# A change to a kernel

A Trainium2 kernel in Tile for eight cores. Each change is traced through the code before it is run; then its result is given, and at the end why.

## The inputs

From the reference program:

~~~python
kernel_name = 'mk_seq_preln_d1_jaxref_r4_6215c9'
~~~

The reference program's inputs, by name, type and shape, before any split over the cores:

~~~text
L0_attn_x: bfloat16 [8, 1024, 256]
L0_attn_in_proj_w: bfloat16 [1024, 256]
L0_attn_conv_w: bfloat16 [512, 512, 4]
L0_attn_conv_b: bfloat16 [512]
L0_attn_dt_w: bfloat16 [512, 512]
L0_attn_dt_b: bfloat16 [512]
L0_attn_A_log: bfloat16 [512, 16]
L0_attn_D: bfloat16 [512]
L0_attn_B_w: bfloat16 [16, 512]
L0_attn_C_w: bfloat16 [16, 512]
L0_attn_out_w: bfloat16 [256, 512]
L0_ffn_gate_w: bfloat16 [8, 256]
L0_ffn_w_gate: bfloat16 [8, 256, 352]
L0_ffn_w_up: bfloat16 [8, 256, 352]
L0_ffn_w_down: bfloat16 [8, 352, 256]
L0_ffn_sw_gate: bfloat16 [256, 352]
L0_ffn_sw_up: bfloat16 [256, 352]
L0_ffn_sw_down: bfloat16 [352, 256]
L0_ffn_shared_gate_w: bfloat16 [1, 256]
~~~

## The kernel

This version passes the check below.

~~~python
from contextlib import ExitStack, nullcontext
from concourse import mybir
from concourse.masks import make_identity
OP = mybir.AluOpType
ACT = mybir.ActivationFunctionType
BF = mybir.dt.bfloat16
F32 = mybir.dt.float32
C8 = ("core_a", "core_b", "hbm")
GROUPS = [list(range(8))]
T, DM, DI, NS = 1024, 256, 512, 16
YS = 4
MANUAL = {mybir.EngineType.Activation, mybir.EngineType.DVE, mybir.EngineType.PE}
SIZES = (384, 384, 256)
STARTS = (0, 384, 768)
NCH = len(SIZES)
LM = max(SIZES)
E, I = 8, 352
ITS = [(0, 128), (128, 128), (256, 96)]
EPS_A, EPS_B = 1.078125, 9.275972843170166e-07
EXPM5 = 0.006737946999085467
def input_shard_spec():
    return {"L0_attn_x": (C8, None, None), "L0_attn_conv_w": (C8, None, None)}
def kernel(tc, ins, outs):
    nc = tc.nc
    V, S, G, PE, SP = nc.vector, nc.scalar, nc.gpsimd, nc.tensor, nc.sync
    g = {k.split("_", 1)[1]: v for k, v in ins.items()}
    x_d = g["attn_x"]
    with ExitStack() as st:
        const = st.enter_context(tc.sbuf_pool(name="const", bufs=1))
        chk = st.enter_context(tc.sbuf_pool(name="chk", bufs=2))
        ring = st.enter_context(tc.sbuf_pool(name="ring", bufs=4))
        wk = st.enter_context(tc.sbuf_pool(name="wk", bufs=2))
        sm = st.enter_context(tc.sbuf_pool(name="sm", bufs=2))
        ident = const.tile([128, 128], BF, name="ident")
        make_identity(nc, ident[:])
        load_cm = tc.sbuf_pool(name="load", bufs=1)
        load = load_cm.__enter__()
        ps0_cm = tc.psum_pool(name="ps0", bufs=8)
        ps0 = ps0_cm.__enter__()
        def pst(shape, dt=F32):
            return ps0.tile(list(shape), dt, name="ps0_t", tag="ps0_t")
        cw = load.tile([64, DI * 4], BF, name="cw")
        SP.dma_start(out=cw[:], in_=g["attn_conv_w"][:, :, :].rearrange("o i k -> o (i k)"))
        ipx = load.tile([128, 4, DM], BF, name="ipx")
        SP.dma_start(out=ipx[:], in_=g["attn_in_proj_w"][0:DI, :].rearrange("(a p) c -> p a c", p=128))
        xs = const.tile([128, 8, DM], BF, name="xs")
        SP.dma_start(out=xs[:], in_=x_d[0, :, :].rearrange("(a p) c -> p a c", p=128))
        ipz = load.tile([128, 4, DM], BF, name="ipz")
        SP.dma_start(out=ipz[:], in_=g["attn_in_proj_w"][DI:2 * DI, :].rearrange("(a p) c -> p a c", p=128))
        dtw = load.tile([128, 4, DI], BF, name="dtw")
        SP.dma_start(out=dtw[:], in_=g["attn_dt_w"][:, :].rearrange("(a p) i -> p a i", p=128))
        bcw = load.tile([32, DI], BF, name="bcw")
        SP.dma_start(out=bcw[0:16, :], in_=g["attn_B_w"][:, :])
        SP.dma_start(out=bcw[16:32, :], in_=g["attn_C_w"][:, :])
        alog = load.tile([128, 4, NS], BF, name="alog")
        SP.dma_start(out=alog[:], in_=g["attn_A_log"][:, :].rearrange("(a p) n -> p a n", p=128))
        small = load.tile([128, 3, 4], BF, name="small")
        with nc.allow_non_contiguous_dma("per-channel vectors"):
            for k, nm in enumerate(("attn_conv_b", "attn_dt_b", "attn_D")):
                SP.dma_start(out=small[:, k, :], in_=g[nm][:].rearrange("(a p) -> p a", p=128))
        ow = const.tile([128, 2, DI], BF, name="ow")
        SP.dma_start(out=ow[:], in_=g["attn_out_w"][:, :].rearrange("(a p) i -> p a i", p=128))
        gw = const.tile([9, DM], BF, name="gw")
        SP.dma_start(out=gw[0:8, :], in_=g["ffn_gate_w"][:, :])
        SP.dma_start(out=gw[8:9, :], in_=g["ffn_shared_gate_w"][:, :])
        last_act, manual, last_pow = [None], [False], [None]
        def act(*args, **kw):
            if manual[0]:
                S.activation(*args, **kw)
                return
            with tc.issue_after(last_act[0]) if last_act[0] is not None else nullcontext():
                i = S.activation(*args, **kw)
            last_act[0] = i.ins if hasattr(i, "ins") else i
        mhalf = const.tile([128, 8], F32, name="mhalf")
        V.memset(mhalf[:], -0.5)
        pre = load.tile([128, 1], F32, name="pre")
        act(pre[:], mhalf[:, 0:1], ACT.Silu)
        zer = const.tile([1, 128], BF, name="zer")
        V.memset(zer[:], 0.0)
        NBM = LM // 64
        duT = [const.tile([128, NBM, 128], BF, name=f"duT{i}") for i in range(6)]
        Bd = [const.tile([128, NBM, NS, 64], BF, name=f"Bd{i}") for i in range(2)]
        for t_ in duT:
            V.memset(t_[64:128, :, :], 0.0)
        eps = const.tile([1, 2, 384], BF, name="eps")
        V.memset(eps[:, 0, :], EPS_A)
        V.memset(eps[:, 1, :], EPS_B)
        xnT = const.tile([128, 2, 3 + T], BF, name="xnT")
        V.memset(xnT[:, :, 0:3], 0.0)
        hl = const.tile([128, 4, NS], BF, name="hl")
        zs = const.tile([128, 4, T], BF, name="zs")
        def bd_pad(i, after):
            with tc.issue_after(after):
                G.memset(Bd[i][64:128, :, :, :], 0.0)
            SP.dma_start(out=Bd[i][64:65, :, :, :].rearrange("p a b c -> p (a b c)").rearrange("p (x y) -> p x y", y=384),
                        in_=eps[:, 1, :].unsqueeze(1).to_broadcast([1, 16, 384]))
        for i in range(6):
            SP.dma_start(out=duT[i][64:65, :, :].rearrange("p a c -> p (a c)").rearrange("p (x y) -> p x y", y=384),
                        in_=eps[:, 0, :].unsqueeze(1).to_broadcast([1, 2, 384]))
        def ln_stats(mv, src):
            stt = sm.tile([128, 6], F32, name="stt")
            V.bn_stats(stt[:], src)
            V.bn_aggr(mv, stt[:])
        def ln_rstd(mv, n):
            rs = sm.tile([128, n], F32, name="rs", padded_shape=[128, 8])
            ve = sm.tile([128, n], F32, name="ve", padded_shape=[128, 8])
            V.tensor_scalar(ve[:], mv[:, 0:n, 1], 1e-5, None, OP.add)
            pw_i = G.tensor_tensor(rs[:], ve[:], mhalf[:, 0:n], OP.pow)
            last_pow[0] = pw_i.ins if hasattr(pw_i, "ins") else pw_i
            return rs
        smf = const.tile([128, 3, 4], F32, name="smf")
        wcv = const.tile([128, 8, DI], BF, name="wcv")
        bcT = const.tile([128, 4, 32], BF, name="bcT")
        dtT = const.tile([128, 4, DI], BF, name="dtT")
        def conv(c, o, u, ps_):
            for _ in conv_steps(c, o, u, ps_, 8, now):
                pass
        def now(lag, fn):
            fn()
        def conv_steps(c, o, u, ps_, per, later):
            t0, L = STARTS[c], SIZES[c]
            pu = ps_((128, L))
            for n in range(8):
                k, cc_ = n // 2, n % 2
                PE.matmul(pu[:], lhsT=wcv[:, cc_ * 4 + k, o * 128:(o + 1) * 128], rhs=xnT[:, cc_, t0 + k:t0 + k + L],
                          start=(n == 0), stop=(n == 7))
                if n % per == per - 1 and n < 7:
                    yield
            later(1, lambda: S.activation(u[:, o, :], pu[:], ACT.Identity, bias=smf[:, 0, o:o + 1]))
            yield
        def new_u(c):
            return chk.tile([128, 4, SIZES[c]], BF, name=f"u{c}", bufs=1)
        man = tc.manual_schedule(engines=MANUAL)
        man.__enter__()
        manual[0] = True
        warm = pst((128, 128))
        for _ in range(28):
            PE.matmul(warm[:], lhsT=ident[:], rhs=ident[:], start=True, stop=True)
        mv1 = const.tile([128, 8, 2], F32, name="mv1")
        rs1 = []
        def stats(lo, hi):
            for tt in range(lo, hi):
                stt = sm.tile([128, 6], F32, name="stt")
                V.bn_stats(stt[:], xs[:, tt, :])
                V.bn_aggr(mv1[:, tt, :], stt[:])
            rs1.append(ln_rstd(mv1[:, lo:hi, :], hi - lo))
        xns = {}
        def normed(tt):
            xns[tt] = wk.tile([128, DM], BF, name="xn", bufs=3)
            V.tensor_scalar(xns[tt][:], xs[:, tt, :], mv1[:, tt, 0:1], rs1[tt // 4][:, tt % 4:tt % 4 + 1], OP.subtract, OP.mult)
        def to_xnT(tt):
            pt = pst((128, 2, 128), BF)
            for cc_ in range(2):
                PE.transpose(pt[:, cc_, :], xns[tt][:, cc_ * 128:(cc_ + 1) * 128], ident[:])
            S.copy(xnT[:, :, tt * 128 + 3:tt * 128 + 131], pt[:])
        stats(0, 4)
        stats(4, 8)
        cwT = load.tile([128, 4, 4, 64], BF, name="cwT")
        for k in range(4):
            p0 = pst((128, 4, 64), BF)
            for ib in range(4):
                PE.transpose(p0[:, ib, :], cw[:].rearrange("o (i k) -> o i k", k=4)[:, ib * 128:(ib + 1) * 128, k], ident[0:64, 0:64])
            S.copy(cwT[:, k, :, :], p0[:])
        mine = load.tile([128, 8, 64], BF, name="mine")
        for c in range(2):
            p1 = pst((128, 4, 64))
            for k in range(4):
                for ib in range(4):
                    PE.matmul(p1[:, k, :], lhsT=ipx[:, ib, c * 128:(c + 1) * 128], rhs=cwT[:, k, ib, :],
                              start=(ib == 0), stop=(ib == 3))
            S.copy(mine[:, c * 4:c * 4 + 4, :], p1[:])
        wcr = wcv[:].rearrange("p k (r o) -> p k r o", o=64)
        with tc.collective(replica_groups=GROUPS, shared_outs=[wcr], sems=1) as cc:
            (recv,) = cc.sems
            n_ = cc.remote_dma_broadcast_einops(wcr, mine[:], remote_sem=recv, repeat="R p k o -> S p k R o")
            cc.wait_inc(recv, n_, acquire=[wcr])
        bd_pad(0, last_pow[0])
        for tt in range(4):
            normed(tt)
        zT = const.tile([128, 2, DI], BF, name="zT")
        for c in range(2):
            p4 = pst((128, DI), BF)
            for a in range(4):
                PE.transpose(p4[:, a * 128:(a + 1) * 128], ipz[:, a, c * 128:(c + 1) * 128], ident[:])
            V.tensor_copy(zT[:, c, :], p4[:])
        for tt in range(4):
            to_xnT(tt)
        for tt in range(4, 8):
            normed(tt)
        for tt in range(4, 8):
            to_xnT(tt)
        def zproj(lo, n, o, al, cp):
            pz = al((128, n))
            for cc_ in range(2):
                PE.matmul(pz[:], lhsT=zT[:, cc_, o * 128:(o + 1) * 128], rhs=xnT[:, cc_, 3 + lo:3 + lo + n],
                          start=(cc_ == 0), stop=(cc_ == 1))
            cp(1, lambda: S.activation(zs[:, o, lo:lo + n], pz[:], ACT.Silu))
        for o in range(4):
            zproj(0, SIZES[0], o, pst, now)
        for ib in range(4):
            p2 = pst((128, DI), BF)
            for a in range(4):
                PE.transpose(p2[:, a * 128:(a + 1) * 128], dtw[:, a, ib * 128:(ib + 1) * 128], ident[:])
            V.tensor_copy(dtT[:, ib, :], p2[:])
        p5 = pst((128, 4, 32), BF)
        for ib in range(4):
            PE.transpose(p5[:, ib, :], bcw[:, ib * 128:(ib + 1) * 128], ident[0:32, 0:32])
        V.tensor_copy(bcT[:], p5[:])
        V.tensor_copy(smf[:], small[:])
        hdtb = const.tile([128, 4], F32, name="hdtb")
        V.tensor_scalar(hdtb[:], smf[:, 1, :], 0.5, None, OP.mult)
        An = const.tile([128, 4, NS], F32, name="An")
        act(An[:], alog[:], ACT.Exp)
        mx = load.tile([128, 1], F32, name="mx")
        V.tensor_reduce(mx[:], An[:].rearrange("p a n -> p (a n)"), mybir.AxisListType.X, OP.max)
        big = load.tile([128, 2], BF, name="big")
        V.memset(big[:, 1:2], 1.0)
        V.tensor_scalar(big[:, 0:1], mx[:], 5.0, None, OP.is_gt)
        V.tensor_scalar(An[:], An[:], -0.5, None, OP.mult)
        u0 = new_u(0)
        conv(0, 0, u0, pst)
        conv(0, 1, u0, pst)
        pf = pst((1, 1))
        PE.matmul(pf[:], lhsT=big[:, 0:1], rhs=big[:, 1:2], start=True, stop=True)
        flag = const.tile([1, 1], mybir.dt.int32, name="flag")
        V.tensor_scalar(flag[:], pf[:], 0.5, None, OP.is_gt)
        clip_on = nc.values_load(flag[0:1, 0:1], engines=(mybir.EngineType.DVE,), min_val=0, max_val=1)
        dD = const.tile([128, 4, 128], BF, name="dD")
        for a in range(4):
            V.tensor_scalar(dD[:, a, :], ident[:], smf[:, 2, a:a + 1], None, OP.mult)
        conv(0, 2, u0, pst)
        conv(0, 3, u0, pst)
        owT = const.tile([128, 4, DM], BF, name="owT")
        gT = const.tile([128, 2, 9], BF, name="gT")
        ps0_cm.__exit__(None, None, None)
        psw = st.enter_context(tc.psum_pool(name="psw", bufs=3, reuse_waits="tile"))
        psb = st.enter_context(tc.psum_pool(name="psb", bufs=2, reuse_waits="tile"))
        psy = st.enter_context(tc.psum_pool(name="psy", bufs=1, reuse_waits="tile"))
        pso = st.enter_context(tc.psum_pool(name="pso", bufs=1, reuse_waits="tile"))
        c_d = nc.dram_tensor("c_scr", [NCH, 16, LM], BF)
        w_d = nc.dram_tensor("w_scr", [NCH, 9, LM], BF)
        def ps(shape, dt=F32):
            return psw.tile(list(shape), dt, name="psm_t", tag="psm_t", bufs=2)
        def psa(shape, dt=F32):
            return psw.tile(list(shape), dt, name="psa_t", tag="psa_t", bufs=1)
        class Steps:
            def __init__(self):
                self.t, self.q = 0, []
            def later(self, lag, fn):
                self.q.append((self.t + lag, fn))
            def tick(self):
                self.t += 1
                due = [f for w, f in self.q if w <= self.t]
                self.q = [(w, f) for w, f in self.q if w > self.t]
                for f in due:
                    f()
        chunks = [dict(Cb={}, dt={}) for _ in range(NCH)]
        def load_c(c, q):
            L = SIZES[c]
            t = chk.tile([128, 4, L], BF, name=f"cb{q}", bufs=1, padded_shape=[128, 4, LM])
            SP.dma_start(out=t[:], in_=c_d[c, q * 4:q * 4 + 4, 0:L].unsqueeze(0).to_broadcast([128, 4, L]))
            chunks[c]["Cb"][q] = t
        def mk_bd(c, n0, nn, eng):
            NB = SIZES[c] // 64
            btk = chunks[c]["btk"]
            eng.tensor_tensor(Bd[c % 2][0:64, 0:NB, n0:n0 + nn, :],
                              btk[:, :, n0:n0 + nn].unsqueeze(3).to_broadcast([64, NB, nn, 64]),
                              ident[0:64, 0:64].unsqueeze(1).unsqueeze(1).to_broadcast([64, NB, nn, 64]), OP.mult)
        def mk_dt(c, o, later, lag=1):
            d, L = chunks[c], SIZES[c]
            NB = L // 64
            u = d["u"]
            pd = psa((128, L))
            for k in range(4):
                PE.matmul(pd[:], lhsT=dtT[:, k, o * 128:(o + 1) * 128], rhs=u[:, k, :], start=(k == 0), stop=(k == 3))
            def tanh():
                th = wk.tile([128, L], F32, name="th", padded_shape=[128, LM])
                S.activation(th[:], pd[:], ACT.Tanh, bias=hdtb[:, o:o + 1], scale=0.5)
                def mul():
                    dt = chk.tile([128, L], F32, name="dt", bufs=5, padded_shape=[128, LM])
                    d["dt"][o] = dt
                    V.tensor_scalar(dt[:], th[:], 2e-4 - 1.0, 1.0, OP.max, OP.add)
                    du = wk.tile([128, L], BF, name="du", padded_shape=[128, LM])
                    V.scalar_tensor_tensor(du[:], dt[:], 2.0, u[:, o, :], OP.min, OP.mult)
                    def tr():
                        pt = psa((64, NB, 128), BF)
                        for tb in range(NB):
                            PE.transpose(pt[:, tb, :], du[:, tb * 64:(tb + 1) * 64], ident[:])
                        if c == 0 and o == 0:
                            V.tensor_copy(duT[0][0:64, 0:NB, :], pt[:])
                        else:
                            later(lag, lambda: S.copy(duT[(c * 4 + o) % 6][0:64, 0:NB, :], pt[:]))
                    if c == 0 and o == 0:
                        d["tr0"] = tr
                    else:
                        later(lag, tr)
                later(2 * lag, mul)
            later(lag, tanh)
        def mk_b(c, later, al=None):
            d, L = chunks[c], SIZES[c]
            NB, u = L // 64, d["u"]
            pbt = (al or psa)((64, NB, NS))
            for tb in range(NB):
                for k in range(4):
                    PE.matmul(pbt[:, tb, :], lhsT=u[:, k, tb * 64:(tb + 1) * 64], rhs=bcT[:, k, 0:16], start=(k == 0), stop=(k == 3))
            def ev():
                d["btk"] = wk.tile([64, NB, NS], BF, name="btk", padded_shape=[64, NBM, NS])
                V.tensor_scalar(d["btk"][:], pbt[:], 0.5, None, OP.mult)
            later(1, ev)
        def mk_c(c, later, al=None):
            d, L = chunks[c], SIZES[c]
            pb = (al or psa)((16, L))
            for k in range(4):
                PE.matmul(pb[:], lhsT=bcT[:, k, 16:32], rhs=d["u"][:, k, :], start=(k == 0), stop=(k == 3))
            def ev():
                bcs = wk.tile([16, L], BF, name="bcs", padded_shape=[16, LM])
                S.copy(bcs[:], pb[:])
                SP.dma_start(out=c_d[c, :, 0:L], in_=bcs[:])
            later(1, ev)
        def phase_conv(c, per):
            chunks[c]["u"] = new_u(c)
            for o in range(4):
                yield from conv_steps(c, o, chunks[c]["u"], ps, per, later)
                yield
        def phase_dt(c, gap):
            mk_b(c, later)
            yield
            yield
            mk_c(c, later)
            yield
            yield
            for i in range(max(16, 3 * gap + 1)):
                if i < 16:
                    mk_bd(c, i, 1, G)
                if i % gap == 0 and i // gap < 4:
                    mk_dt(c, i // gap, later)
                yield
        def first():
            for o in range(1, 4):
                mk_dt(0, o, later)
                for _ in range(5):
                    yield
                if o == 1:
                    bd_pad(1, last_pow[0])
            for _ in range(18):
                yield
            for ib in range(0, 4, 2):
                p4 = ps((128, 2, 2, 128), BF)
                for i in range(2):
                    for a in range(2):
                        PE.transpose(p4[:, i, a, :], ow[:, a, (ib + i) * 128:(ib + i + 1) * 128], ident[:])
                later(2, lambda p4=p4, ib=ib: V.tensor_copy(owT[:, ib:ib + 2, :], p4[:].rearrange("p i a b -> p i (a b)")))
                yield
                yield
            p6 = ps((128, 2, 16), BF)
            for c in range(2):
                PE.transpose(p6[:, c, 0:9], gw[:, c * 128:(c + 1) * 128], ident[0:9, 0:9])
            later(2, lambda: V.tensor_copy(gT[:], p6[:, :, 0:9]))
            for _ in range(16):
                yield
            burst[0] = True
            for o in range(4):
                for lo in (SIZES[0], SIZES[0] + (T - SIZES[0]) // 2):
                    zproj(lo, (T - SIZES[0]) // 2, o, ps, later)
                    yield
            burst[0] = False
        a_t, py_t, burst, n_exp, bcp = {}, {}, [False], [0], []
        def exp_one():
            c, i = divmod(n_exp[0], 64)
            if c >= NCH:
                return
            o, n = divmod(i, 16)
            L = SIZES[c]
            k = n_exp[0] // 8
            if i % 8 == 0:
                a_t[k] = ring.tile([128, 8, L], BF, name="a", bufs=4, padded_shape=[128, 8, LM])
            act(a_t[k][:, n % 8, :], chunks[c]["dt"][o][:], ACT.Exp, scale=An[:, o, n:n + 1])
            n_exp[0] += 1
        def exp_ok():
            c, i = divmod(n_exp[0], 64)
            return c < NCH and i // 16 in chunks[c]["dt"]
        h_t, pb_t = {}, {}
        def emit_b(gi):
            c, i = divmod(gi, 64)
            if c >= NCH:
                return
            o, n = divmod(i, 16)
            L = SIZES[c]
            with tc.high_priority(offset=400):
                pb = psb.tile([128, L], F32, name="pb", padded_shape=[128, 512])
                for tb in range(L // 64):
                    PE.matmul(pb[:, tb * 64:(tb + 1) * 64], lhsT=duT[(c * 4 + o) % 6][:, tb, :], rhs=Bd[c % 2][:, tb, n, :],
                              start=True, stop=True)
            pb_t[gi] = pb
        def scan_one(c, i):
            o, n = divmod(i, 16)
            q = n // 4
            L = SIZES[c]
            if n % 4 == 0:
                h_t[c, o, q] = ring.tile([128, 4, L], BF, name="h", bufs=7, padded_shape=[128, 4, LM])
            h = h_t[c, o, q]
            a = a_t[c * 8 + i // 8]
            if i % 8 == 0:
                with tc.If(clip_on != 0):
                    V.tensor_scalar(a[:], a[:], EXPM5, None, OP.max)
            V.tensor_tensor_scan(h[:, n % 4, :], a[:, n % 8, :], pb_t.pop(c * 64 + i)[:],
                                 0.0 if c == 0 else hl[:, o, n:n + 1], op0=OP.mult, op1=OP.add)
            if n % 4 == 3:
                if c < NCH - 1:
                    G.tensor_copy(hl[:, o, q * 4:q * 4 + 4], h[:, :, L - 1])
                late = o == 3 and q >= 2
                (V if late else G).tensor_tensor(h[:], h[:], chunks[c]["Cb"][q][:], OP.mult)
        def y_mm(c, o, n):
            d = chunks[c]
            L = SIZES[c]
            h = h_t[c, o, n // 4]
            if n == 0:
                py_t[0] = psy.tile([128, L], F32, name="py", padded_shape=[128, 512])
                PE.matmul(py_t[0][:], lhsT=dD[:, o, :], rhs=d["u"][:, o, :], start=True, stop=False)
            py = py_t[0]
            PE.matmul(py[:], lhsT=ident[:], rhs=h[:, n % 4, :], start=False, stop=(n == 15))
            if n == 15:
                if o == 0:
                    d["yg"] = chk.tile([128, 4, L], BF, name="yg", bufs=1, padded_shape=[128, 4, LM])
                later(2, lambda: V.tensor_tensor(d["yg"][:, o, :], py[:], zs[:, o, STARTS[c]:STARTS[c] + L], OP.mult))
        y_at = {}
        for c in range(NCH):
            for o in range(4):
                for n in range(16):
                    e = o * 16 + n // 4 * 4 + 3
                    lag = (4, 3, 3)[c]
                    w = e + 4 * lag - 3 + n % 4
                    if o == 3:
                        w = (64 + n // 4, (60 + n // 2) if n < 8 else 62 + n // 4, {48: 60, 52: 61, 56: 62, 60: 64}[e - 3])[c]
                    y_at.setdefault(c * 64 + w, []).append((c, o, n))
        main = Steps()
        later = main.later
        def scan(c, gens):
            for i in range(64):
                gi = c * 64 + i
                main.tick()
                for s0, g_ in gens:
                    if i >= s0:
                        next(g_, None)
                for key in y_at.pop(gi, ()):
                    y_mm(*key)
                cnt = 0
                while not burst[0] and exp_ok() and cnt < (2 if n_exp[0] - gi < (10 if gi < 32 else 22) else 1) and n_exp[0] < 8 * (gi // 8 + 4):
                    exp_one()
                    cnt += 1
                scan_one(c, i)
                emit_b(gi + 2)
                if c + 1 < NCH and i >= 48 and i % 4 == 3:
                    load_c(c + 1, (i - 48) // 4)
            for _, g_ in gens:
                for _ in g_:
                    main.tick()
        def keep_warm(k):
            t = pso.tile([128, 4, DM], F32, name="pos")
            for _ in range(k):
                PE.matmul(t[:, 0:2, :], lhsT=ident[:], rhs=wcv[:, 0, :].rearrange("p (a b) -> p a b", a=2), start=True, stop=True)
        pre_o = {}
        def early_oproj(c):
            for tt in range(SIZES[c] // 128):
                pre_o[tt] = (psa, ps)[tt % 2]((128, DM))
                for k in range(3):
                    PE.matmul(pre_o[tt][:], lhsT=chunks[c]["yg"][:, k, tt * 128:(tt + 1) * 128], rhs=owT[:, k, :],
                              start=(k == 0), stop=False)
        def moe(c):
            d = chunks[c]
            L = SIZES[c]
            TT, T0 = L // 128, STARTS[c] // 128
            last = c == NCH - 1
            bc = bcp[0]
            def go(n=1):
                for _ in range(n):
                    yield
            x1 = bc.tile([128, TT, DM], F32, name="x1", padded_shape=[128, LM // 128, DM])
            x2T = bc.tile([128, 2, L], BF, name="x2T", padded_shape=[128, 2, LM])
            wT = bc.tile([9, L], BF, name="wT", padded_shape=[9, LM])
            mv = sm.tile([128, 8, 2], F32, name="mv")
            for tt in range(TT):
                def oproj(tt=tt):
                    po = pre_o[tt] if last else ps((128, DM))
                    for k in range(3 if last else 0, 4):
                        PE.matmul(po[:], lhsT=d["yg"][:, k, tt * 128:(tt + 1) * 128], rhs=owT[:, k, :],
                                  start=(k == 0), stop=(k == 3))
                    later(1, lambda: V.tensor_tensor(x1[:, tt, :], po[:], xs[:, T0 + tt, :], OP.add))
                    later(2, lambda: ln_stats(mv[:, tt, :], x1[:, tt, :]))
                oproj()
                if not last:
                    yield from go()
            if last:
                keep_warm(8)
            yield from go()
            yield from go()
            rs = ln_rstd(mv, TT)
            yield from go(4)
            for tt in range(TT):
                def norm(tt=tt):
                    x2 = wk.tile([128, DM], BF, name="xn", bufs=3)
                    V.tensor_scalar(x2[:], x1[:, tt, :], mv[:, tt, 0:1], rs[:, tt:tt + 1], OP.subtract, OP.mult)
                    def tr():
                        pt = ps((128, 2, 128), BF)
                        for cc_ in range(2):
                            PE.transpose(pt[:, cc_, :], x2[:, cc_ * 128:(cc_ + 1) * 128], ident[:])
                        later(1, lambda: S.copy(x2T[:, :, tt * 128:(tt + 1) * 128], pt[:]))
                    later(1, tr)
                norm()
                yield from go()
            sl, wts, xes = {}, {}, {}
            def psbt(shape):
                return psb.tile(list(shape), F32, name="pb", padded_shape=[128, 512])
            def weights(e):
                if e >= 9:
                    return
                wg = bc.tile([128, 2, I], BF, name="wg", bufs=3)
                wu = bc.tile([128, 2, I], BF, name="wu", bufs=4)
                wd = bc.tile([128, 3, DM], BF, name="wd", bufs=3)
                sg_, su_, sd_ = ((g["ffn_w_gate"][e, :, :], g["ffn_w_up"][e, :, :], g["ffn_w_down"][e, :, :]) if e < 8 else
                                 (g["ffn_sw_gate"][:, :], g["ffn_sw_up"][:, :], g["ffn_sw_down"][:, :]))
                SP.dma_start(out=wg[:], in_=sg_.rearrange("(c p) i -> p c i", p=128))
                SP.dma_start(out=wu[:], in_=su_.rearrange("(c p) i -> p c i", p=128))
                SP.dma_start(out=wd[:, 0:2, :], in_=sd_[0:256, :].rearrange("(k p) h -> p k h", p=128))
                SP.dma_start(out=wd[0:96, 2, :], in_=sd_[256:352, :])
                wts[e] = (wg, wu, wd)
            def gate(e, it, lag=1, al=None):
                o, sz = ITS[it]
                if it == 0:
                    weights(e)
                pg = (al or (psa if c and it == 0 else ps))((128, L))
                for cc_ in range(2):
                    PE.matmul(pg[0:sz, :], lhsT=wts[e][0][:, cc_, o:o + sz], rhs=x2T[:, cc_, :], start=(cc_ == 0), stop=(cc_ == 1))
                def silu():
                    sl[e, it] = bc.tile([128, L], BF, name="sl", bufs=10, padded_shape=[128, LM])
                    act(sl[e, it][0:sz, :], pg[0:sz, :], ACT.Silu)
                later(lag, silu)
            def mk_xe(e):
                if e >= 9:
                    return
                xe = bc.tile([128, 2, L], BF, name="xe", bufs=3, padded_shape=[128, 2, LM])
                xes[e] = xe
                if last:
                    pwb = psy.tile([128, L], F32, name="py", padded_shape=[128, 512])
                    PE.matmul(pwb[:], lhsT=ident[0:9, e:e + 1].to_broadcast([9, 128]), rhs=wT[:], start=True, stop=True)
                    later(1, lambda: V.tensor_tensor(xe[:], x2T[:], pwb[:].unsqueeze(1).to_broadcast([128, 2, L]), OP.mult))
                else:
                    (V if e < 3 else G).tensor_tensor(xe[:], x2T[:], wb[:, e, :].unsqueeze(1).to_broadcast([128, 2, L]), OP.mult)
            def ups(e, it):
                wu, wd = wts[e][1:]
                o, sz = ITS[it]
                pu = psb.tile([128, L], F32, name="pb", padded_shape=[128, 512]) if last else ps((128, L))
                for cc_ in range(2):
                    PE.matmul(pu[0:sz, :], lhsT=wu[:, cc_, o:o + sz], rhs=xes[e][:, cc_, :], start=(cc_ == 0), stop=(cc_ == 1))
                def mul():
                    av = bc.tile([128, L], BF, name="av", bufs=4, padded_shape=[128, LM])
                    V.tensor_tensor(av[0:sz, :], sl[e, it][0:sz, :], pu[0:sz, :], OP.mult)
                    def down():
                        for tt in range(TT):
                            PE.matmul(pos[:, tt, :], lhsT=av[0:sz, tt * 128:(tt + 1) * 128], rhs=wd[0:sz, it, :],
                                      start=False, stop=(e == 8 and it == 2), skip_group_check=True)
                    later(1, down)
                later(1, mul)
            yield from go(2)
            pl = ps((128, TT, 9))
            for tt in range(TT):
                for cc_ in range(2):
                    PE.matmul(pl[:, tt, :], lhsT=x2T[:, cc_, tt * 128:(tt + 1) * 128], rhs=gT[:, cc_, :],
                              start=(cc_ == 0), stop=(cc_ == 1))
            if last:
                gate(0, 0, 6)
                gate(0, 1, 6)
                gate(0, 2, 6, psbt)
                gate(1, 0, 6, psbt)
                pos = pso.tile([128, 4, DM], F32, name="pos")
                PE.matmul(pos[:, 0:2, :], lhsT=zer[:], rhs=wcv[0:1, 0, :].rearrange("p (a b) -> p a b", a=2),
                          start=True, stop=False, skip_group_check=True)
            yield from go()
            lg = sm.tile([128, TT, 9], F32, name="lg", padded_shape=[128, 4, 9])
            V.tensor_copy(lg[:], pl[:])
            m8 = sm.tile([128, TT, 8], F32, name="m8", padded_shape=[128, 4, 8])
            for tt in range(TT):
                V.max(m8[:, tt, :], lg[:, tt, 0:8])
            we = sm.tile([128, TT, 9], F32, name="we", padded_shape=[128, 4, 9])
            V.memset(we[:, :, 8:9], 1.0)
            V.tensor_tensor(we[:, :, 0:8], lg[:, :, 0:8], m8[:, :, 1:2].to_broadcast([128, TT, 8]), OP.is_ge)
            su = sm.tile([128, TT], F32, name="su", padded_shape=[128, 4])
            V.tensor_tensor(su[:], m8[:, :, 0], m8[:, :, 1], OP.add)
            lm = sm.tile([128, TT, 9], F32, name="lm", padded_shape=[128, 4, 9])
            V.tensor_scalar(lm[:, :, 8:9], lg[:, :, 8:9], 0.5, None, OP.mult)
            V.scalar_tensor_tensor(lm[:, :, 0:8], su[:].unsqueeze(2).to_broadcast([128, TT, 8]), -0.5, lg[:, :, 0:8],
                                   OP.mult, OP.add)
            yield from go(1)
            S.activation(lm[:], lm[:], ACT.Tanh)
            yield from go()
            V.tensor_scalar(lm[:], lm[:], 0.5, 0.5, OP.mult, OP.add)
            w9 = sm.tile([128, TT, 9], BF, name="w9", padded_shape=[128, 4, 9])
            V.tensor_tensor(w9[:], lm[:], we[:], OP.mult)
            yield from go()
            pw = ps((9, TT, 128), BF)
            for tt in range(TT):
                PE.transpose(pw[:, tt, :], w9[:, tt, :], ident[:])
            yield from go()
            (V.tensor_copy if last else S.copy)(wT[:], pw[:].rearrange("p a b -> p (a b)"))
            if not last:
                SP.dma_start(out=w_d[c, :, 0:L], in_=wT[:])
                wb = bc.tile([128, 9, L], BF, name="wb", padded_shape=[128, 9, LM])
                SP.dma_start(out=wb[:], in_=w_d[c, :, 0:L].unsqueeze(0).to_broadcast([128, 9, L]))
            if not last:
                pos = pso.tile([128, 4, DM], F32, name="pos")
                for i in range((TT + 1) // 2):
                    PE.matmul(pos[:, 2 * i:2 * i + 2, :], lhsT=zer[:], rhs=wcv[0:1, 0, :].rearrange("p (a b) -> p a b", a=2),
                              start=True, stop=False, skip_group_check=True)
            yield from go()
            if last:
                gates = [(e, it) for e in range(9) for it in range(3)][4:]
                mk_xe(0)
                gate(*gates.pop(0))
                yield from go()
                mk_xe(1)
                yield from go()
                gate(*gates.pop(0))
                for e in range(9):
                    for it in range(3):
                        ups(e, it)
                        if gates:
                            gate(*gates.pop(0))
                        yield from go()
                        if it == 1:
                            mk_xe(e + 2)
            else:
                for e0 in range(0, 9, 3):
                    lst = [(e, it) for e in range(e0, e0 + 3) for it in range(3)]
                    burst[0] = True
                    for i, (e, it) in enumerate(lst):
                        gate(e, it)
                        if i % 2 or i == 8:
                            yield from go()
                    yield from go()
                    burst[0] = False
                    if e0 == 0:
                        yield from go(3)
                        for e in range(3):
                            mk_xe(e)
                            yield from go()
                    for i, (e, it) in enumerate(lst):
                        ups(e, it)
                        if it == 2:
                            mk_xe(e + 3)
                        if i % 2 or i == 8:
                            yield from go()
            yield from go(2)
            fin = bc.tile([128, TT, DM], BF, name="fin", padded_shape=[128, LM // 128, DM])
            d["fin"] = fin
            for tt in range(TT):
                V.tensor_tensor(fin[:, tt, :], pos[:, tt, :], x1[:, tt, :], OP.add)
        def send(c):
            TT = SIZES[c] // 128
            for i0 in range(0, TT, 2):
                ix = range(i0, min(TT, i0 + 2))
                got = [bcp[0].tile([128, 8, DM], BF, name="got", bufs=2) for _ in ix]
                with tc.collective(replica_groups=GROUPS, shared_outs=[t_[:] for t_ in got], sems=len(got)) as cc:
                    ks = [cc.remote_dma_broadcast_einops(t_[:], chunks[c]["fin"][:, i, :], remote_sem=sem, repeat="R p f -> S p R f")
                          for t_, i, sem in zip(got, ix, cc.sems)]
                    for t_, k, sem in zip(got, ks, cc.sems):
                        cc.wait_inc(sem, k, acquire=[t_[:]])
                for t_, i in zip(got, ix):
                    t0 = STARTS[c] + i * 128
                    SP.dma_start(out=outs[0][:, t0:t0 + 128, :].rearrange("r p f -> p r f"), in_=t_[:])
        chunks[0]["u"] = u0
        d0, u0q = chunks[0], Steps()
        mk_dt(0, 0, now)
        mk_b(0, u0q.later, ps)
        u0q.tick()
        mk_c(0, now, ps)
        for q in range(4):
            load_c(0, q)
        mk_bd(0, 0, 2, V)
        d0["tr0"]()
        for n in range(6, 16, 2):
            mk_bd(0, n, 2, G)
        for _ in range(8):
            exp_one()
        emit_b(0)
        emit_b(1)
        mk_bd(0, 2, 1, V)
        for n in range(3, 6):
            later(n - 2, lambda n=n: mk_bd(0, n, 1, V))
        load_cm.__exit__(None, None, None)
        bcp.append(st.enter_context(tc.sbuf_pool(name="bc", bufs=1, reuse_waits="tile")))
        scan(0, [(0, first()), (1, phase_conv(1, 2)), (25, phase_dt(1, 8)), (30, phase_conv(2, 2))])
        scan(1, [(0, phase_dt(2, 12)), (6, moe(0))])
        send(0)
        scan(2, [(4, moe(1))])
        send(1)
        early_oproj(NCH - 1)
        for w in sorted(y_at):
            for key in y_at[w]:
                y_mm(*key)
        main.tick()
        main.tick()
        for _ in moe(NCH - 1):
            main.tick()
        man.__exit__(None, None, None)
        send(NCH - 1)
~~~

## The check

Each version is built for the chip and then run in the instruction-level simulator with its race detector on. The run must end, and the outputs must be finite and agree with the reference within bounds. A version can fail by a data race, a semaphore race, a deadlock, NaN or inf, wrong values, a read of memory that it has not written, or a refusal by the build. The simulator fills memory that was never written with NaN and refuses most reads of bytes that still belong to an earlier tile. Tile gives a tile its slot at its first write; tiles of one tag take their slots in the order in which the code first writes them, while other ready work may be reordered; a deadlock over slots is found when the kernel is built.

## Change 1, to the kernel above

~~~diff
--- before.py
+++ after.py
@@ -449,6 +449,8 @@
                     exp_one()
                     cnt += 1
                 scan_one(c, i)
+                if c == 0 or i < 28 and i > 8:
+                    PE.matmul(pso.tile([128, 4, DM], F32, name="pos")[:, 0, :], lhsT=ident[:], rhs=wcv[:, 0, 0:256], start=True, stop=True)
                 emit_b(gi + 2)
                 if c + 1 < NCH and i >= 48 and i % 4 == 3:
                     load_c(c + 1, (i - 48) // 4)
~~~

### Trace

1. The diff has one hunk, inside `scan`, between `scan_one(c, i)` and `emit_b(gi + 2)`. It adds a PE matmul into a fresh `pso.tile([128, 4, DM], F32, name="pos")`, slice `[:, 0, :]`, reading `ident` and `wcv[:, 0, 0:256]`. The condition parses as `c == 0 or (i < 28 and i > 8)`. Pool `pso` has `bufs=1`; the tag `pos` is shared with `keep_warm` and with the accumulator in `moe`.

2. Operand check. The output is [128, 256] fp32, 1024 bytes, inside one 2 KiB bank. `lhsT` is [128, 128] bf16 and `rhs` is [128, 256] bf16, with a contraction of 128. `wcv` is filled by the broadcast and acquired by `cc.wait_inc(recv, n_, acquire=[wcr])` before any scan. Both operands are in SBUF and were written earlier, so the instruction itself is legal.

3. Space check. The PSUM banks are `psm_t` 2, `psa_t` 1, `pb` 2, `py` 1, and `pos` 4096 bytes, which is 2. That makes 8 of 8. The same shape and tag add no slot, so the total stays at 8.

4. Does `scan(0, ...)` conflict over `pos`? The trips i = 0, 1, ..., 63 each create a tile with one writer and no reader. The generators of `scan(0)` are `first`, `phase_conv` and `phase_dt`, and none writes `pos`. Each tile's only accessor is done before the next tile's write on the same in-order PE stream, so 64 tiles pass through the single slot.

5. For `scan(1, [(0, phase_dt(2, 12)), (6, moe(0))])`, the added matmul runs at i = 9..27. When does `moe(0)` first write its own `pos`? SIZES[0] = 384, so TT = 3. The generators are advanced in each trip before the added line.

6. Yields of `moe(0)` by trip: `oproj` at i = 6, 7, 8; two `go()` at 9 and 10; `ln_rstd` then `go(4)` at 11 to 14; `norm` at 15, 16, 17; `go(2)` at 18 and 19; `pl` at 20; the `lg`/`lm` group at 21; `ACT.Tanh` at 22; `w9` at 23; the `pw` transposes at 24. Trip 25 resumes with the copy to `wT`, then `pos = pso.tile(...)` and two zeroing matmuls with `lhsT=zer[:]`, then yields.

7. Trips 9 to 24 of `scan(1)`: `moe(0)` has not yet taken the slot, so the 16 added tiles come and go as in step 4. The zeroing at i = 25 takes the slot after the tile of i = 24 ends.

8. Trip 25: after that zeroing, the added line creates another `pos` tile and writes it. Is the slot free by then? The accumulator is still to be written by `PE.matmul(pos[:, tt, :], ... start=False, ...)` in `down`, and read by `V.tensor_tensor(fin[:, tt, :], pos[:, tt, :], x1[:, tt, :], OP.add)`. From i = 26 to 30 the five gate yields run, and `ups` comes later still, so no `down` has been emitted by trip 25, or by trip 27.

9. The new tile's first write must therefore wait for the release of the accumulator, which depends on every `down` matmul and on the `fin` reads. PE is in `MANUAL`, so its code order is kept: the added matmul stands before all those `down` matmuls on PE. The matmul waits for `fin`, `fin` waits for the `down` matmuls, and these wait behind the added matmul. That is a cycle, and with one slot there is no other place for the tile.

10. Could PE pass the waiting instruction? The Trainium skill's TensorE page says only LDWEIGHTS is pulled ahead, while matmuls stay in program order. The cycle stays closed.

11. `scan(2, ...)` starts `moe(1)` at i = 4, so its `pos` zeroing falls at i = 23, and the added trips 23 to 27 would form the same cycle. The final `moe(2)` runs outside `scan` and is untouched.

12. Would overwritten sums appear first? They would need the slot to be handed over early, while the release depends on all accessors of the older tile, so the block is met before any overwrite. The finding is a slot deadlock on `pos` at c = 1, i = 25. It is certain on every schedule that keeps PE order, and it should be found when the kernel is built.

Verdict before the run: it deadlocks (chance of passing: 3 in 100).

### Result

The version deadlocked.

~~~text
concourse.bass_interp.DeadlockException: Deadlock detected!
Tile wg_2649 (needed by I-2652, InstDMACopy from kernel.py::524) is waiting for a slot of tag 'wg' (without tag= or offset=, a tile's tag is its name) of pool 'bc' (bufs=3); all of that tag's slots are held by wg_2278, wg_2309, wg_2367.
Tile wd_2651 (needed by I-2654, InstDMACopy from kernel.py::526) is waiting for a slot of tag 'wd' (without tag= or offset=, a tile's tag is its name) of pool 'bc' (bufs=3); all of that tag's slots are held by wd_2280, wd_2311, wd_2369.
Tile wu_2689 (needed by I-2692, InstDMACopy from kernel.py::525) is waiting for a slot of tag 'wu' (without tag= or offset=, a tile's tag is its name) of pool 'bc' (bufs=4); all of that tag's slots are held by wu_2279, wu_2310, wu_2368, wu_2650.
Tile cb0_2861 (needed by I-2862, InstDMACopy from kernel.py::261) is waiting for a slot of tag 'cb0' (without tag= or offset=, a tile's tag is its name) of pool 'chk' (bufs=1); all of that tag's slots are held by cb0_1563.
Tile cb1_2979 (needed by I-2980, InstDMACopy from kernel.py::261) is waiting for a slot of tag 'cb1' (without tag= or offset=, a tile's tag is its name) of pool 'chk' (bufs=1); all of that tag's slots are held by cb1_1631.
Tile cb2_3058 (needed by I-3059, InstDMACopy from kernel.py::261) is waiting for a slot of tag 'cb2' (without tag= or offset=, a tile's tag is its name) of pool 'chk' (bufs=1); all of that tag's slots are held by cb2_1710.
Tile cb3_3159 (needed by I-3160, InstDMACopy from kernel.py::261) is waiting for a slot of tag 'cb3' (without tag= or offset=, a tile's tag is its name) of pool 'chk' (bufs=1); all of that tag's slots are held by cb3_1770.
Tile pos_2269 (needed by I-2270, InstMatmult from kernel.py::453) is waiting for a slot of tag 'pos' (without tag= or offset=, a tile's tag is its name) of pool 'pso' (bufs=1); all of that tag's slots are held by pos_2263.
[cut]
~~~

## Trying a fix

Step 9's cycle: `pos_2269`, line 453, waits for the one slot, held by `pos_2263`, the accumulator of `moe(0)`. Step 11 gives the same slip in `scan(2)`. A repair must stop the added tiles before each accumulator's trip, 25 and 23, so the bound depends on `c`.

~~~diff
--- before.py
+++ after.py
@@ -450,5 +450,5 @@
                     cnt += 1
                 scan_one(c, i)
-                if c == 0 or i < 28 and i > 8:
+                if c == 0 or i < 27 - 2 * c and i > 8:
                     PE.matmul(pso.tile([128, 4, DM], F32, name="pos")[:, 0, :], lhsT=ident[:], rhs=wcv[:, 0, 0:256], start=True, stop=True)
                 emit_b(gi + 2)
~~~

The bound gives trips 9 to 24 at c = 1 and 9 to 22 at c = 2, so each added tile precedes the accumulator of its scan on PE. At c = 2 the first one waits for the `fin` reads of `moe(0)`, all emitted when `scan(1)` drained its generators. Banks stay at 8. The remaining risk is a miscounted yield or a second fault that the deadlock hid; neither seems likely. Chance of passing: 94 in 100.

The patched version passed the check.

The run confirms that the bounded tiles build and run; it was not on a chip. The patch cures the fault and keeps 94 of the 102 added matmuls, giving up trips 25 to 27 at c = 1 and 23 to 27 at c = 2. "A repair must stop the added tiles before each accumulator's trip, 25 and 23, so the bound depends on `c`" overstates: `i < 23` would suit both. The c = 2 bound was not tested alone.

## Why change 1 failed

Tile releases a tile only after all its accessors, and `MANUAL` lists PE, whose code order is kept. A new tile of a one-slot tag therefore cannot be asked for on PE before the open accumulator's last matmul. Before the change the tag was reused safely: each accumulator's `fin` additions were emitted before the next request, and `keep_warm(8)` comes after `moe(1)` has finished and before the last accumulator.

On a chip. The build stops while the instructions are being ordered, so no program exists and nothing reaches a chip.

The trace in hindsight. The forecast before the change was run was right. Steps 8 and 9 decided it, and the yield count of step 6 holds, as do the 16 earlier added tiles of step 7 and the 8 banks of step 3. Step 9 took the kept PE order from `MANUAL` without a printed definition of `manual_schedule`; the result agrees with it. The second site, in step 11, was never run on its own: the patched version bounds both sites, and its pass agrees with both counts.

To carry over. When a matmul is added that takes a new tile of a one-slot PSUM tag, find any accumulator of that tag still open at that trip. If its remaining matmuls come later on the same engine, and that engine's code order is kept as `MANUAL` does for PE here, the new tile can never get the slot.
